# A change to a kernel

A Trainium2 kernel in raw Bass. Each change is traced through the code before it is run; then its result is given, and at the end why.

## The inputs

The reference program's inputs, by name, type and shape:

~~~text
L0_attn_a_x: float32 [8, 512, 256]
L0_attn_a_w_attn: float32 [768, 256]
L0_attn_a_b_attn: float32 [768]
L0_attn_a_w_proj: float32 [256, 256]
L0_attn_a_b_proj: float32 [256]
L0_attn_a_w_assign: float32 [64, 256]
L0_attn_b_w_qkv: float32 [256, 768]
L0_attn_b_w_proj: float32 [256, 256]
L0_ffn_router_w: float32 [8, 256]
L0_ffn_router_b: float32 [8]
L0_ffn_expert_w: float32 [8, 256, 256]
L0_ffn_expert_b: float32 [8, 256]
~~~

## The kernel

This version passes the check below. Parts that the changes do not touch are left out, as marked.

~~~python
import concourse.bass as bass
from concourse import mybir
# ... lines 3 to 8 stand in the diff
P = 128
B, T, C = 8, 512, 256
H, HD = 16, 16
# ... lines 12 to 17 stand in the diff
            if 0 <= n + ahead < B:
                body(item, n + ahead, (n + ahead) % 2)
    partial(-2)
    partial(-1)
    with eng.Fori(0, B // 2 - 1) as j:
        for par in range(2):
            for ahead, item in step:
                body(item, j * 2 + (par + ahead), (par + ahead) % 2)
    partial(B - 2)
    partial(B - 1)
# ... lines 28 to 30 left out
class Uses:
    def __init__(self, banks, full, empty, names):
        self.banks, self.full, self.empty, self.names = banks, full, empty, names
# ... lines 34 to 37 left out
    def claim(self, pe, n, name):
        b, k = self.at(name)
        pe.wait_ge(self.empty[b], n * self.per[b] + (k + 1))
        return self.banks[b]
    def filled(self, ins, name):
        ins.then_inc(self.full[self.at(name)[0]], 1)
    def filled_bank(self, eng, n, name):
        b, k = self.at(name)
        eng.wait_ge(self.full[b], n * self.per[b] + (k + 1))
        return self.banks[b]
    def emptied(self, ins, name):
        ins.then_inc(self.empty[self.at(name)[0]], 1)
    def brought_out(self, eng, n, names, claimed=None):
        for b in range(len(self.banks)):
            ks = [self.at(x)[1] for x in names if self.at(x)[0] == b]
            if ks and (claimed is None or self.at(claimed)[0] != b):
                eng.wait_ge(self.empty[b], n * self.per[b] + (max(ks) + 2))
def first_stats(nc, dve, X, stats, s_x, s_stats):
    for b in range(B):
        dve.wait_ge(s_x[b], 16)
        for t in range(b * NT, (b + 1) * NT):
            nc.vector.bn_stats(stats[:, t, :], X[:, t, :]).then_inc(s_stats, 1)
    dve.wait_ge(s_stats, B * NT)
def ln_rstd(nc, dve, stats, mean, rstd, scr, s_var, s_sqrt):
    me, mo = stats[:, :, 1], stats[:, :, 4]
    half, dif, var, std = (scr[:, i, :] for i in range(4))
    tt = nc.vector.tensor_tensor
    tt(out=half, in0=me, in1=mo, op=ALU.add).then_inc(s_var, 1)
    tt(out=dif, in0=me, in1=mo, op=ALU.subtract).then_inc(s_var, 1)
    tt(out=var, in0=stats[:, :, 2], in1=stats[:, :, 5], op=ALU.add).then_inc(s_var, 1)
    dve.wait_ge(s_var, 3)
    nc.vector.tensor_scalar(mean[:], half, 0.5, None, ALU.mult).then_inc(s_var, 1)
    nc.vector.tensor_scalar(var, var, 1.0 / C, EPS, ALU.mult, ALU.add).then_inc(s_var, 1)
    nc.vector.tensor_scalar(dif, dif, 0.5, None, ALU.mult).then_inc(s_var, 1)
    dve.wait_ge(s_var, 6)
    tt(out=half, in0=dif, in1=dif, op=ALU.mult).then_inc(s_var, 1)
    dve.wait_ge(s_var, 7)
    tt(out=var, in0=var, in1=half, op=ALU.add).then_inc(s_var, 1)
    dve.wait_ge(s_sqrt, 1)
    nc.vector.reciprocal(rstd[:], std).then_inc(s_var, 1)
    dve.wait_ge(s_var, 9)
    tt(out=half, in0=rstd[:], in1=rstd[:], op=ALU.mult).then_inc(s_var, 1)
    dve.wait_ge(s_var, 10)
    tt(out=half, in0=half, in1=var, op=ALU.mult).then_inc(s_var, 1)
    dve.wait_ge(s_var, 11)
    nc.vector.tensor_scalar(half, half, -0.5, 1.5, ALU.mult, ALU.add).then_inc(s_var, 1)
    dve.wait_ge(s_var, 12)
    tt(out=rstd[:], in0=rstd[:], in1=half, op=ALU.mult).then_inc(s_var, 1)
# ... lines 86 to 89 left out
def cluster_attention(nc, X, stats, ident, w, s_x, more_loads):
    with ExitStack() as ctx:
        sb = lambda name, shape, dt=fp32: ctx.enter_context(nc.sbuf_tensor("a_" + name, shape, dt))
        sem = lambda name: ctx.enter_context(nc.semaphore("a_" + name))
        GS = 64
        NCL = 64
# ... lines 96 to 109 left out
        tabq = sb("tabq", [P, GS])
        tabk = sb("tabk", [P, T])
        tabc = sb("tabc", [P, H8, NCL])
        own16 = sb("own16", [P, 32])
        mask = sb("mask", [P, NT, KEYS])
        rstd = sb("rstd", [P, B * NT])
        mean = sb("mean", [P, B * NT])
        scr = sb("scr", [P, 4, B * NT])
        xn = sb("xn", [P, NT, C])
        xT = sb("xT", [P, 2, T])
# ... lines 120 to 122 left out
        lmax = sb("lmax", [NT, 16])
# ... lines 124 to 134 left out
        V = [sb(f"V{e}", [P, 2, NT, H, DV]) for e in range(2)]
# ... lines 136 to 141 left out
        bank = [ctx.enter_context(nc.psum_tensor(f"a_bank{i}", [P, 512], fp32)) for i in range(8)]
        S, TB, O, PB, MB = bank[0:2], bank[2:4], bank[4], bank[5:7], bank[7]
        PREP = ["xn", "lg", "xT0", "xT1", "lgT", "q0", "lexp", "k0", "k1", "lsum", "wT", "q1", "xb", "v0", "xbT",
# ... lines 145 to 148 left out
        STEP, prep = [], list(PREP)
# ... lines 150 to 163 left out
        s_zero = sem("zeroed")
        s_stats, s_var = sem("first_stats"), sem("variance")
        s_sqrt = sem("sqrt_done")
        s_xn = sem("xn_ready")
# ... lines 168 to 188 left out
        block = ctx.enter_context(nc.Block())
        @block.sync
        def _(sp):
# ... lines 192 to 217 left out
        def _(pool):
            nc.gpsimd.memset(bdK[:], 0.0).then_inc(s_zero, 1)
            for e in range(2):
                last = nc.gpsimd.memset(V[e][:], 1.0)
            last.then_inc(s_zero, 1)
            pool.wait_ge(s_zero, 2)
            pool.wait_ge(s_const, LOADS)
            def body(item, n, par):
                if item == "xn":
                    pool.wait_ge(s_xn, (n + 1) * NT)
                    xb = X[:, bass.ds(n * NT, NT), :]
                    nc.gpsimd.tensor_tensor(out=xb, in0=xb, in1=bp[:].unsqueeze(1).broadcast_to([P, NT, C]),
                                            op=ALU.add).then_inc(s_bias, 1)
                    pool.wait_ge(s_bias, n + 1)
                    pool.nop(nofuse=True)
                elif item.startswith("score"):
                    u = int(item[5:])
                    pool.wait_ge(s_max, n * UNITS + (u + 1))
                    nc.gpsimd.tensor_tensor(
                        out=pr[:, u % RING], in0=pr[:, u % RING],
                        in1=smax[:, u % RING, :].unsqueeze(2).broadcast_to([P, HQ, KEYS]),
                        op=ALU.subtract).then_inc(s_sh, 1)
                    pool.wait_ge(s_sh, n * UNITS + (u + 1))
                    pool.nop(nofuse=True)
            steps(pool, STEP, body)
# ... lines 243 to 349 left out
        def _(act):
            ln_sqrt(nc, act, scr, s_var, s_sqrt)
            def body(item, n, par):
# ... lines 353 to 370 left out
                elif item == "vcl":
                    pre.brought_out(act, n, ["ckv"])
                    for e, r in ((0, 64), (1, 0)):
                        nc.scalar.activation(
                            V[e][r:r + 64, par, :, :, 0:HD],
                            cvb[r:r + 64, :].rearrange("p (h d) -> p h d", h=H).unsqueeze(1)
                            .broadcast_to([64, NT, H, HD]), ACT.Copy).then_inc(s_vc, 1)
# ... lines 378 to 382 left out
                elif item.startswith("turn"):
# ... lines 384 to 386 left out
                    nc.scalar.activation(pT[:, u % 2], TB[u % 2][:].rearrange("p (h q) -> p h q", h=HQ),
                                         ACT.Copy).then_inc(s_pT, 1)
# ... lines 389 to 394 left out
        def _(pe):
            mm = nc.tensor.matmul
# ... lines 397 to 399 left out
            pe.wait_ge(s_zero, 2)
            def body(item, n, par):
# ... lines 402 to 406 left out
                if item in ("xT0", "xT1"):
                    kc = int(item[2])
                    for t in range(NT):
                        if kc == 0:
                            pe.wait_ge(s_xn, n * NT + (t + 1))
# ... lines 412 to 487 left out
                elif item.startswith("yT"):
                    t = int(item[2:])
                    pe.wait_ge(s_y, n * NT + (t + 1))
                    for kc in range(2):
                        last = nc.tensor.transpose(gb[:, kc * P:(kc + 1) * P], y[:, t % 2, kc * P:(kc + 1) * P],
                                                   ident[:])
                elif item.startswith("pj"):
                    t = int(item[2:])
                    for kc in range(2):
                        last = mm(gb[:, 0:C], yT[:, t % 2, kc, :], wpT[:, kc, :], start=(kc == 0), stop=(kc == 1))
                if item in pre.names:
                    pre.filled(last, item)
# ... lines 500 to 647 stand in the diff
            for use in USES:
# ... lines 649 to 687 stand in the diff
        sem = lambda name: ctx.enter_context(nc.semaphore("b_" + name))
        M = 64
        HH, H8 = 2, 8
        NS = H // 2
        AW = M + HD
        ITERS = 6
        GROUPS = [(0, 4), (4, 8)]
        NA = NT * HH
        RING = 5
        wq, wp, hmask, bones = weights.tensors
        rstd = sb("rstd", [P, B * NT])
        mean = sb("mean", [P, B * NT])
        scr = sb("scr", [P, 4, B * NT])
        xn = sb("xn", [P, NT, C])
        xT = sb("xT", [P, 2, T])
# ... lines 703 to 725 left out
        pc = sb("pc", [P, 2, T])
# ... lines 727 to 732 left out
        bank = [ctx.enter_context(nc.psum_tensor(f"b_bank{i}", [P, 512], fp32)) for i in range(8)]
        EARLY, LATE, I = bank[0:4], bank[4:6], bank[6:8]
        PREP = ["xn", "xT0", "xT1", "q0", "k0", "q1", "k1", "v0", "v1", "S20", "S21"]
# ... lines 736 to 744 left out
        STEP = []
# ... lines 746 to 748 left out
        for k, item in enumerate(inverse):
# ... lines 750 to 758 left out
        s_zero, s_var, s_sqrt = sem("zeroed"), sem("variance"), sem("sqrt_done")
        s_xn = sem("xn_ready")
# ... lines 761 to 785 left out
        def step(n, i, gr):
            return n * (ITERS * len(GROUPS)) + (i * len(GROUPS) + gr + 1)
        block = ctx.enter_context(nc.Block())
        @block.gpsimd
        def _(pool):
            for z in (bdK2, zbd, klm, rbd):
                nc.gpsimd.memset(z[:], 0.0).then_inc(s_zero, 1)
            pool.wait_ge(s_zero, 4)
            def heads(x):
                return x.rearrange("p (h m) -> p h m", m=M)
            def body(item, n, par):
                if item[:2] == "sa":
                    u = int(item[2:])
                    late.brought_out(pool, n, [item])
                    pool.wait_ge(s_amax, n * NA + (u + 1))
                    p = heads(pa[:, u % RING])
                    nc.gpsimd.tensor_tensor(out=p, in0=p, in1=amax[:, u % RING].unsqueeze(2).broadcast_to([P, H8, M]),
                                            op=ALU.subtract).then_inc(s_asub, 1)
                    pool.wait_ge(s_asub, n * NA + (u + 1))
                    pool.nop(nofuse=True)
                elif item[:2] == "na":
                    u = int(item[2:])
                    pool.wait_ge(s_asum, n * (2 * NA) + (2 * u + 2))
                    p = heads(pa[:, u % RING])
                    nc.gpsimd.tensor_tensor(out=p, in0=p,
                                            in1=asum[:, u % RING, 1].unsqueeze(2).broadcast_to([P, H8, M]),
                                            op=ALU.mult).then_inc(s_norm, 1)
                    pool.wait_ge(s_norm, n * NA + (u + 1))
                    pool.nop(nofuse=True)
            steps(pool, STEP, body)
        @block.vector
        def _(dve):
# ... lines 818 to 822 left out
            def body(item, n, par):
                if item == "xn":
                    for t in range(NT):
                        tt = n * NT + t
# ... lines 827 to 863 left out
                elif item in ("d0", "d1"):
                    j = int(item[1])
                    gb = early.filled_bank(dve, n, item)
                    early.emptied(V.tensor_reduce(out=dmax[:, 4 * j:4 * j + 4],
                                                  in_=gb[:].rearrange("p (s m) -> p s m", m=P),
                                                  axis=AX.X, op=ALU.max), item)
# ... lines 870 to 897 left out
                elif item[:2] == "sa":
                    u = int(item[2:])
                    gb = late.filled_bank(dve, n, item)
                    V.tensor_reduce(out=amax[:, u % RING], in_=gb[:].rearrange("p (h m) -> p h m", m=M),
                                    axis=AX.X, op=ALU.max).then_inc(s_amax, 1)
# ... lines 903 to 952 left out
        def _(act):
            ln_sqrt(nc, act, scr, s_var, s_sqrt)
            A = nc.scalar.activation
            def body(item, n, par):
# ... lines 957 to 1027 left out
        def _(pe):
            mm = nc.tensor.matmul
# ... lines 1030 to 1033 left out
            def body(item, n, par):
                use = early if item in early.names else late if item in late.names else None
                gb = use.claim(pe, n, item) if use else None
                last = None
                if item[:2] == "xT":
                    kc = int(item[2])
                    for t in range(NT):
                        if kc == 0:
                            pe.wait_ge(s_xn, n * NT + (t + 1))
# ... lines 1043 to 1102 left out
                elif item[0] == "R":
# ... lines 1104 to 1106 left out
                    if i > 0:
                        pe.wait_ge(s_aw, step(n, i - 1, gr))
# ... lines 1109 to 1113 left out
                elif item[0] == "N":
                    i, gr = int(item[1]), int(item[3])
                    a, b = GROUPS[gr]
                    pe.wait_ge(s_tm, step(n, i, gr))
# ... lines 1118 to 1127 left out
                elif item == "Z":
                    pe.wait_ge(s_aw, step(n, ITERS - 1, len(GROUPS) - 1))
# ... lines 1130 to 1149 left out
class Weights:
    def __init__(self, nc, ctx, label, parts):
        self.tensors = [ctx.enter_context(nc.sbuf_tensor(f"{label}_{name}", shape, fp32)) for name, shape, _ in parts]
        self.loaded = ctx.enter_context(nc.semaphore(f"{label}_loaded"))
        self.loads = []
        for dst, (_, _, src) in zip(self.tensors, parts):
            if isinstance(src, list):
                self.loads += [(dst[:, i], s) for i, s in enumerate(src)]
            else:
                self.loads.append((dst[:], src))
        self.all = 16 * len(self.loads)
    def load(self, sp):
        for dst, src in self.loads:
            sp.dma_start(dst, src).then_inc(self.loaded, 16)
def expert_weights(nc, ctx, w):
    return Weights(nc, ctx, "experts", [
# ... lines 1166 to 1178 stand in the diff
        @block.sync
        def _(sp):
            xv = x.rearrange("b (t p) c -> b p t c", p=P)
            for b in range(B):
# ... lines 1183 to 1188 stand in the diff
                                    pattern=[[-1, P]], channel_multiplier=1).then_inc(s_id, 1)
            pool.wait_ge(s_id, 2)
def build(nc, w, out):
    with ExitStack() as ctx:
        X = ctx.enter_context(nc.sbuf_tensor("X", [P, B * NT, C], fp32))
# ... lines 1194 to 1206 stand in the diff
    gs, ncl, per = 64, 64, 8
    pos = np.arange(ncl + gs, dtype=np.float32)[:, None]
    div = np.exp(np.arange(0, HD, 2, dtype=np.float32) * np.float32(-math.log(10000.0) / HD))
    ang = (pos * div).astype(np.float32)
    S = np.stack([np.sin(ang), np.cos(ang)], axis=-1).reshape(ncl + gs, HD).astype(np.float32)
    order = np.array([d // 2 + (HD // 2) * (d % 2) for d in range(HD)])
    R = S[:, order]
    dims = np.arange(P) % HD
    tabq = R[:gs][:, dims].T
    posk = (np.arange(T) // gs) * per + np.arange(T) % gs
    tabk = R[posk][:, dims].T
    tabc = R[:ncl][:, dims].T[:, None, :] * (np.arange(P)[:, None] // HD == np.arange(8)[None])[:, :, None]
    own16 = (np.arange(P)[:, None] // per == np.arange(32)[None]).astype(np.float32)
    row = np.arange(P)
    g = 2 * np.arange(NT)[None, :] + (row // gs)[:, None]
    col = np.arange(2 * gs)
    local = (col // gs)[None, :] == (row // gs)[:, None]
    seen = np.where(local[:, None, :], (col % gs)[None, None, :] <= (row % gs)[:, None, None],
                    (col % gs)[None, None, :] < (g * per)[:, :, None])
# ... lines 1226 to 1234 stand in the diff
    i = {k: np.asarray(v) for k, v in i.items()}
    return {"x": c(i["L0_attn_a_x"]),
            "a_w_attnT": c(i["L0_attn_a_w_attn"].T), "a_w_projT": c(i["L0_attn_a_w_proj"].T),
            "a_b_attn": c(i["L0_attn_a_b_attn"]), "a_bqk": c(i["L0_attn_a_b_attn"][:2 * C].reshape(4, P).T),
# ... lines 1239 to 1245 stand in the diff
    nc = bacc.Bacc("TRN2", target_bir_lowering=False, num_devices=1)
    arrays = {**_layout(inputs), **_tables()}
    w = {n: nc.dram_tensor(f"in_{n}", a.shape, mybir.dt.from_np(a.dtype), kind="ExternalInput").ap()
         for n, a in arrays.items()}
    out = nc.dram_tensor("out", (B, T, C), fp32, kind="ExternalOutput").ap()
    build(nc, w, out)
    r = run(nc, [{f"in_{n}": a for n, a in arrays.items()}], core_ids=[0])
    return r.results[0]["out"]
~~~

## The check

Each version is built for the chip and then run in the instruction-level simulator with its race detector on. The run must end, and the outputs must be finite and agree with the reference within bounds. A version can fail by a data race, a semaphore race, a deadlock, NaN or inf, wrong values, a read of memory that it has not written, or a refusal by the build. The simulator fills memory that was never written with NaN and refuses most reads of bytes that still belong to an earlier tile. The race detector takes semaphore waits and drains, with what follows from them, as order. Queue order serves between TensorE's matmuls and transposes, except in the row-tile case below; on another engine it does not order a compute instruction's write after an earlier compute instruction's read, whatever the distance. It also counts as data races, when nothing orders them, two engines on one PSUM bank and 32-partition quadrant, reads included; two matmuls from different row tiles of one tiling mode into one bank and quadrant; and two Pool instructions in which different Q7 cores both read or both write the same 16 partitions, the cores being counted from each operand's start partition. A wait on an engine's compute instruction covers its earlier compute instructions. Most reads of SBUF or PSUM bytes last written under another tensor's name are refused, padding included.

## Change 1, to the kernel above

~~~diff
--- before.py
+++ after.py
@@ -3,6 +3,7 @@
 from contextlib import ExitStack
 fp32 = mybir.dt.float32
 bf16 = mybir.dt.bfloat16
+i32 = mybir.dt.int32
 ALU = mybir.AluOpType
 ACT = mybir.ActivationFunctionType
 AX = mybir.AxisListType
@@ -12,6 +13,9 @@
 NT = T // P
 E = 8
 EPS = 1e-5
+GROUPS = 2
+CHUNK = 4
+SLOTS = (B * T // GROUPS + E * (P - 1)) // P
 def steps(eng, step, body):
     def partial(n):
         for ahead, item in step:
@@ -500,148 +504,267 @@
                 elif item in out.names:
                     out.filled(last, item)
             steps(pe, STEP, body)
-def moe_ffn(nc, X, stats, ident, weights, phase, more_loads, out):
+def moe_sorted(nc, X, stats, ident, weights, sorting, scratch, phase, more_loads, out):
     with ExitStack() as ctx:
         sb = lambda name, shape, dt=fp32: ctx.enter_context(nc.sbuf_tensor(f"f{phase}_" + name, shape, dt))
         sem = lambda name: ctx.enter_context(nc.semaphore(f"f{phase}_" + name))
-        rw, rb, ew, eb, rank = weights.tensors
+        rw, rb, ew, ebd, rank = weights.tensors
+        below, ones, thresholds, before, slots = sorting.tensors
+        xs, ys, s_clean = scratch
+        TG = B * NT // GROUPS
+        NB = B // GROUPS
+        CHUNKS = [(a, min(a + CHUNK, SLOTS)) for a in range(0, SLOTS, CHUNK)]
+        PAD = TG // 2
+        BACK = 6
+        SHIFTS = [1 << i for i in range((TG - 1).bit_length())]
         rstd = sb("rstd", [P, B * NT])
         mean = sb("mean", [P, B * NT])
         scr = sb("scr", [P, 4, B * NT])
-        xn = sb("xn", [P, NT, C])
+        rows = sb("rows", [P, B * NT, C])
         xT = sb("xT", [P, 2, 2, T])
-        lg = sb("lg", [P, NT, E])
-        lmax = sb("lmax", [P, NT])
-        sh = sb("sh", [P, NT, E])
-        ex = sb("ex", [P, NT, E])
-        first = sb("first", [P, NT, E])
-        wt = sb("wt", [P, NT])
-        best = sb("best", [P, NT])
-        coef = sb("coef", [P, 2, NT, E])
-        coefT = sb("coefT", [E, 2, NT, P])
-        acc = sb("acc", [P, 2, C])
+        lg = sb("lg", [P, TG, E])
+        lmax = sb("lmax", [P, TG])
+        ex = sb("ex", [P, TG, E])
+        best = sb("best", [P, TG])
+        chosen = sb("chosen", [P, GROUPS, TG, E])
+        winv = sb("winv", [P, GROUPS, TG])
+        coef = sb("coef", [P, TG, E])
+        coefT = sb("coefT", [P, GROUPS, P])
+        run = sb("run", [P, 2, PAD + TG, E])
+        total = sb("total", [P, E])
+        above = sb("above", [P, E, TG])
+        ntiles = sb("ntiles", [P, E])
+        lower = sb("lower", [P, E, E])
+        start = sb("start", [P, E])
+        base = sb("base", [P, E])
+        place = sb("place", [P, TG, E])
+        posf = sb("posf", [P, TG])
+        pos = sb("pos", [P, B * NT], i32)
+        owner = sb("owner", [P, SLOTS, E])
+        ownf = sb("ownf", [P, SLOTS])
+        own = sb("own", [P, GROUPS, SLOTS], i32)
+        xg = sb("xg", [P, 2, CHUNK, C])
+        xgT = sb("xgT", [P, 3, 2, P])
+        yg = sb("yg", [P, 2, CHUNK, C])
         bank = [ctx.enter_context(nc.psum_tensor(f"f{phase}_bank{i}", [P, 512], fp32)) for i in range(8)]
-        XB, LG, BI, Y = bank[0:2], bank[2], bank[3], bank[4:8]
         s_var, s_sqrt = sem("variance"), sem("sqrt_done")
+        s_pad = sem("run_padded")
         s_xn = sem("xn_ready")
-        s_out = sem("x_stored")
         s_route = sem("route_steps")
         s_ex = sem("exp_done")
-        s_acc = sem("pair_begun")
-        beside = {(0, 0): ["xn"], (0, 2): ["xT0"], (1, 0): ["xT1"], (1, 2): ["lg"], (1, 3): ["shift"],
-                  (2, 1): ["exp", "first"], (2, 3): ["coef"], (3, 1): ["cT"]}
-        STEP = []
-        for t in range(NT):
-            STEP.append((0, f"b{t}"))
-            for j in range(4):
-                STEP.append((0, f"y{t}.{j}"))
-                STEP += [(1, x) for x in beside.get((t, j), [])]
+        s_total = sem("row_totals")
+        s_sort = sem("sort_steps")
+        s_own = sem("slot_owners")
+        s_sent = [sem(f"rows_sent{g}") for g in range(GROUPS)]
+        s_fetch = [sem(f"chunk_fetched{i}") for i in range(2)]
+        s_stored = [sem(f"chunk_stored{i}") for i in range(2)]
+        s_back = [sem(f"row_back{i}") for i in range(BACK)]
+        s_x = sem("x_done")
+        s_out = sem("x_stored")
         def uses(banks, label, names):
             return Uses(banks, [sem(f"{label}_full{i}") for i in range(len(banks))],
                         [sem(f"{label}_empty{i}") for i in range(len(banks))], names)
-        turned = uses(XB, "turned", ["xT0", "xT1"])
-        routed = uses([LG], "routed", ["lg", "cT"])
-        biased = uses([BI], "biased", [f"b{t}" for t in range(NT)])
-        pairs = uses(Y, "pair", [f"y{t}.{j}" for t in range(NT) for j in range(4)])
-        USES = (turned, routed, biased, pairs)
-        ROUTE = 9
+        route = [x for n in range(B) for x in (f"x{n}.0", f"x{n}.1")]
+        turn = [f"t{g}.{j}" for g in range(GROUPS) for j in range(SLOTS)]
+        turned = uses(bank[0:2], "turned", route + turn)
+        routed = uses([bank[2]], "routed", [f"lg{n}" for n in range(B)])
+        sorted_ = uses([bank[3]], "sorted", [x for g in range(GROUPS) for x in (f"rk{g}", f"cT{g}")])
+        biased = uses(bank[4:6], "biased", [f"b{g}.{q}" for g in range(GROUPS) for q in range(TG // 2)])
+        results = uses(bank[6:8], "result", [f"y{g}.{j}" for g in range(GROUPS) for j in range(SLOTS)])
+        USES = (turned, routed, sorted_, biased, results)
+        ROUTE, SORT = 9, 11 + len(SHIFTS)
+        RUN = (len(SHIFTS)) % 2
         block = ctx.enter_context(nc.Block())
         @block.sync
         def _(sp):
             more_loads(sp)
+            for g in range(GROUPS):
+                sp.wait_ge(s_sent[g], 16 * TG)
+                for c, (a, b) in enumerate(CHUNKS):
+                    k = g * len(CHUNKS) + c
+                    if k >= 2:
+                        pg, pc = divmod(k - 2, len(CHUNKS))
+                        turned.filled_bank(sp, 0, f"t{pg}.{CHUNKS[pc][1] - 1}")
+                        if CHUNKS[pc][1] - CHUNKS[pc][0] > 1:
+                            turned.filled_bank(sp, 0, f"t{pg}.{CHUNKS[pc][1] - 2}")
+                    sp.dma_start(xg[:, k % 2, 0:b - a, :],
+                                 xs[g][a:b].rearrange("s p c -> p s c")).then_inc(s_fetch[k % 2], 16)
             if out is not None:
                 ov = out.rearrange("b (t p) c -> b p t c", p=P)
-                for b in range(B):
-                    pairs.brought_out(sp, b, [f"y{NT - 1}.3"])
-                    sp.dma_start(ov[b], X[:, b * NT:(b + 1) * NT, :]).then_inc(s_out, 16)
+                for n in range(B):
+                    sp.wait_ge(s_x, (n + 1) * NT)
+                    sp.dma_start(ov[n], X[:, n * NT:(n + 1) * NT, :]).then_inc(s_out, 16)
                 sp.wait_ge(s_out, 16 * B)
+        @block.gpsimd
+        def _(pool):
+            nc.gpsimd.memset(run[:, :, 0:PAD, :], 0.0).then_inc(s_pad, 1)
+            pool.wait_ge(s_clean, 16 * GROUPS)
+            for g in range(GROUPS):
+                pool.wait_ge(s_sort, g * SORT + SORT - 2)
+                for t in range(g * TG, (g + 1) * TG):
+                    nc.gpsimd.indirect_dma_start(
+                        out=xs[g].rearrange("s p c -> (s p) c"),
+                        out_offset=bass.IndirectOffsetOnAxis(ap=pos[:, t:t + 1], axis=0),
+                        in_=rows[:, t, :], in_offset=None).then_inc(s_sent[g], 16)
+            for g in range(GROUPS):
+                for k in range((g + 1) * len(CHUNKS) - 2, (g + 1) * len(CHUNKS)):
+                    pool.wait_ge(s_stored[k % 2], 16 * (k // 2 + 1))
+                for t in range(g * TG, (g + 1) * TG):
+                    if t >= BACK:
+                        pool.wait_ge(s_x, t - BACK + 1)
+                    nc.gpsimd.indirect_dma_start(
+                        out=rows[:, t, :], out_offset=None, in_=ys[g].rearrange("s p c -> (s p) c"),
+                        in_offset=bass.IndirectOffsetOnAxis(ap=pos[:, t:t + 1], axis=0)).then_inc(s_back[t % BACK], 16)
         @block.vector
         def _(dve):
             ln_rstd(nc, dve, stats, mean, rstd, scr, s_var, s_sqrt)
             dve.wait_ge(weights.loaded, weights.all)
+            dve.wait_ge(sorting.loaded, sorting.all)
+            dve.wait_ge(s_pad, 1)
             V = nc.vector
-            TTE = [P, NT, E]
-            def body(item, n, par):
-                def steps_from(first):
-                    count = [first]
-                    def step(ins):
-                        ins.then_inc(s_route, 1)
-                        count[0] += 1
-                        dve.wait_ge(s_route, n * ROUTE + count[0])
-                    return step
-                if item == "xn":
-                    for t in range(NT):
-                        tt = n * NT + t
-                        V.tensor_scalar(xn[:, t, :], X[:, bass.ds(tt, 1), :], mean[:, bass.ds(tt, 1)],
-                                        rstd[:, bass.ds(tt, 1)], ALU.subtract, ALU.mult).then_inc(s_xn, 1)
-                elif item == "shift":
-                    gb = routed.filled_bank(dve, n, "lg")
-                    step = steps_from(0)
-                    V.tensor_tensor(out=lg[:], in0=gb[:, 0:NT * E].rearrange("p (t e) -> p t e", e=E),
-                                    in1=rb[:].unsqueeze(1).broadcast_to(TTE), op=ALU.add)\
-                     .then_inc(routed.empty[0], 1)
-                    routed.brought_out(dve, n, ["lg"])
-                    step(V.tensor_reduce(out=lmax[:], in_=lg[:], axis=AX.X, op=ALU.max))
-                    step(V.tensor_tensor(out=sh[:], in0=lg[:], in1=lmax[:].unsqueeze(2).broadcast_to(TTE),
-                                         op=ALU.subtract))
-                elif item == "first":
-                    step = steps_from(2)
-                    step(V.tensor_scalar(first[:], sh[:], 0.0, None, ALU.is_ge))
-                    step(V.tensor_tensor(out=first[:], in0=first[:], in1=rank[:].unsqueeze(1).broadcast_to(TTE),
-                                         op=ALU.mult))
-                    step(V.tensor_reduce(out=best[:], in_=first[:], axis=AX.X, op=ALU.max))
-                    step(V.tensor_tensor(out=first[:], in0=first[:], in1=best[:].unsqueeze(2).broadcast_to(TTE),
-                                         op=ALU.is_equal))
-                elif item == "coef":
-                    dve.wait_ge(s_ex, n + 1)
-                    step = steps_from(6)
-                    step(V.tensor_reduce(out=wt[:], in_=ex[:], axis=AX.X, op=ALU.add))
-                    step(V.reciprocal(best[:], wt[:]))
-                    step(V.tensor_tensor(out=coef[:, par], in0=first[:],
-                                         in1=best[:].unsqueeze(2).broadcast_to(TTE), op=ALU.mult))
-                elif item == "cT":
-                    gb = routed.filled_bank(dve, n, item)
-                    routed.emptied(V.tensor_copy(coefT[:, par], gb[0:E, :].rearrange("e (t p) -> e t p", t=NT)),
-                                   item)
-                elif item[0] == "b":
-                    t = int(item[1])
-                    gb = biased.filled_bank(dve, n, item)
-                    x = X[:, bass.ds(n * NT + t, 1), :]
-                    biased.emptied(V.tensor_tensor(out=acc[:, t % 2].unsqueeze(1), in0=x,
-                                                   in1=gb[:, 0:C].unsqueeze(1), op=ALU.add), item)
-                elif item[0] == "y":
-                    t, j = int(item[1]), int(item[3])
-                    a = acc[:, t % 2]
-                    gb = pairs.filled_bank(dve, n, item)
-                    if j == 0:
-                        biased.brought_out(dve, n, [f"b{t}"])
-                    else:
-                        pairs.brought_out(dve, n, [f"y{t}.{j - 1}"])
-                    V.scalar_tensor_tensor(out=a, in0=gb[:, 0:C], scalar=coef[:, par, t, 2 * j:2 * j + 1], in1=a,
-                                           op0=ALU.mult, op1=ALU.add).then_inc(s_acc, 1)
-                    dve.wait_ge(s_acc, n * (4 * NT) + (4 * t + j + 1))
-                    x = X[:, bass.ds(n * NT + t, 1), :]
-                    if j == 3:
-                        dve.nop(nofuse=True)
-                    pairs.emptied(V.scalar_tensor_tensor(
-                        out=(x.squeeze(1) if j == 3 else a), in0=gb[:, C:2 * C],
-                        scalar=coef[:, par, t, 2 * j + 1:2 * j + 2], in1=a, op0=ALU.mult, op1=ALU.add), item)
-                    if j == 3:
-                        pairs.brought_out(dve, n, [item])
-                        dve.nop(nofuse=True)
-                        V.bn_stats(stats[:, bass.ds(n * NT + t, 1), :], x)
-            steps(dve, STEP, body)
+            tt = V.tensor_tensor
+            def route(g):
+                for n in range(g * NB, (g + 1) * NB):
+                    for t in range(n * NT, (n + 1) * NT):
+                        V.tensor_scalar(rows[:, t, :], X[:, t, :], mean[:, t:t + 1], rstd[:, t:t + 1],
+                                        ALU.subtract, ALU.mult).then_inc(s_xn, 1)
+                    if n > g * NB:
+                        logits(g, n - 1)
+                logits(g, (g + 1) * NB - 1)
+            def logits(g, n):
+                gb = routed.filled_bank(dve, 0, f"lg{n}")
+                a = (n - g * NB) * NT
+                if a == 0 and g > 0:
+                    dve.wait_ge(s_ex, g)
+                routed.emptied(tt(out=lg[:, a:a + NT, :], in0=gb[:, 0:NT * E].rearrange("p (t e) -> p t e", e=E),
+                                  in1=rb[:].unsqueeze(1).broadcast_to([P, NT, E]), op=ALU.add), f"lg{n}")
+            def choose(g):
+                TTE = [P, TG, E]
+                k = g * ROUTE
+                first = chosen[:, g]
+                routed.brought_out(dve, 0, [f"lg{(g + 1) * NB - 1}"])
+                V.tensor_reduce(out=lmax[:], in_=lg[:], axis=AX.X, op=ALU.max).then_inc(s_route, 1)
+                dve.wait_ge(s_route, k + 1)
+                tt(out=lg[:], in0=lg[:], in1=lmax[:].unsqueeze(2).broadcast_to(TTE), op=ALU.subtract).then_inc(s_route, 1)
+                dve.wait_ge(s_route, k + 2)
+                V.tensor_scalar(first, lg[:], 0.0, None, ALU.is_ge).then_inc(s_route, 1)
+                dve.wait_ge(s_route, k + 3)
+                tt(out=first, in0=first, in1=rank[:].unsqueeze(1).broadcast_to(TTE), op=ALU.mult).then_inc(s_route, 1)
+                dve.wait_ge(s_route, k + 4)
+                V.tensor_reduce(out=best[:], in_=first, axis=AX.X, op=ALU.max).then_inc(s_route, 1)
+                dve.wait_ge(s_route, k + 5)
+                tt(out=first, in0=first, in1=best[:].unsqueeze(2).broadcast_to(TTE), op=ALU.is_equal).then_inc(s_route, 1)
+                dve.wait_ge(s_route, k + 6)
+            def sort(g):
+                first = chosen[:, g]
+                k = g * SORT
+                V.tensor_reduce(out=total[:], in_=first.rearrange("p t e -> p e t"), axis=AX.X, op=ALU.add)\
+                 .then_inc(s_total, 1)
+                V.tensor_copy(run[:, 0, PAD:PAD + TG, :], first).then_inc(s_sort, 1)
+                for i, d in enumerate(SHIFTS):
+                    dve.wait_ge(s_sort, k + 1 + i)
+                    tt(out=run[:, (i + 1) % 2, PAD:PAD + TG, :], in0=run[:, i % 2, PAD:PAD + TG, :],
+                       in1=run[:, i % 2, PAD - d:PAD + TG - d, :], op=ALU.add).then_inc(s_sort, 1)
+                k += 1 + len(SHIFTS)
+                gb = sorted_.filled_bank(dve, 0, f"rk{g}")
+                tt(out=above[:], in0=gb[:, E:2 * E].unsqueeze(2).broadcast_to([P, E, TG]),
+                   in1=thresholds[:, 0:TG].unsqueeze(1).broadcast_to([P, E, TG]), op=ALU.is_gt).then_inc(s_sort, 1)
+                dve.wait_ge(s_sort, k + 1)
+                V.tensor_reduce(out=ntiles[:], in_=above[:], axis=AX.X, op=ALU.add).then_inc(s_sort, 1)
+                dve.wait_ge(s_sort, k + 2)
+                tt(out=lower[:], in0=ntiles[:].unsqueeze(1).broadcast_to([P, E, E]), in1=before[:], op=ALU.mult)\
+                    .then_inc(s_sort, 1)
+                dve.wait_ge(s_sort, k + 3)
+                V.tensor_reduce(out=start[:], in_=lower[:], axis=AX.X, op=ALU.add).then_inc(s_sort, 1)
+                dve.wait_ge(s_sort, k + 4)
+                sorted_.emptied(V.scalar_tensor_tensor(out=base[:], in0=start[:], scalar=float(P), in1=gb[:, 0:E],
+                                                       op0=ALU.mult, op1=ALU.add), f"rk{g}")
+                sorted_.brought_out(dve, 0, [f"rk{g}"])
+                tt(out=place[:], in0=run[:, RUN, PAD - 1:PAD + TG - 1, :],
+                   in1=base[:].unsqueeze(1).broadcast_to([P, TG, E]), op=ALU.add).then_inc(s_sort, 1)
+                dve.wait_ge(s_sort, k + 5)
+                tt(out=place[:], in0=place[:], in1=first, op=ALU.mult).then_inc(s_sort, 1)
+                dve.wait_ge(s_sort, k + 6)
+                V.tensor_reduce(out=posf[:], in_=place[:], axis=AX.X, op=ALU.add).then_inc(s_sort, 1)
+                dve.wait_ge(s_sort, k + 7)
+                V.tensor_copy(pos[:, g * TG:(g + 1) * TG], posf[:]).then_inc(s_sort, 1)
+                tt(out=owner[:], in0=slots[:].unsqueeze(2).broadcast_to([P, SLOTS, E]),
+                   in1=start[:].unsqueeze(1).broadcast_to([P, SLOTS, E]), op=ALU.is_ge).then_inc(s_sort, 1)
+                dve.wait_ge(s_sort, k + 9)
+                V.tensor_reduce(out=ownf[:], in_=owner[:], axis=AX.X, op=ALU.add).then_inc(s_sort, 1)
+                dve.wait_ge(s_sort, k + 10)
+                V.tensor_scalar(own[:, g], ownf[:], 1.0, None, ALU.subtract).then_inc(s_own, 1)
+                k = g * ROUTE + 6
+                dve.wait_ge(s_ex, g + 1)
+                V.tensor_reduce(out=best[:], in_=ex[:], axis=AX.X, op=ALU.add).then_inc(s_route, 1)
+                dve.wait_ge(s_route, k + 1)
+                V.reciprocal(winv[:, g], best[:]).then_inc(s_route, 1)
+                dve.wait_ge(s_route, k + 2)
+                if g > 0:
+                    sorted_.filled_bank(dve, 0, f"cT{g - 1}")
+                tt(out=coef[:], in0=first, in1=winv[:, g].unsqueeze(2).broadcast_to([P, TG, E]), op=ALU.mult)\
+                    .then_inc(s_route, 1)
+            def bias(g):
+                for q in range(TG // 2):
+                    gb = biased.filled_bank(dve, 0, f"b{g}.{q}")
+                    x = X[:, g * TG + 2 * q:g * TG + 2 * q + 2, :]
+                    biased.emptied(tt(out=x, in0=x, in1=gb[:].rearrange("p (t c) -> p t c", t=2), op=ALU.add),
+                                   f"b{g}.{q}")
+            def combine(g):
+                biased.brought_out(dve, 0, [f"b{g}.{TG // 2 - 1}", f"b{g}.{TG // 2 - 2}"])
+                for t in range(g * TG, (g + 1) * TG):
+                    dve.wait_ge(s_back[t % BACK], 16 * (t // BACK + 1))
+                    V.scalar_tensor_tensor(out=X[:, t, :], in0=rows[:, t, :], scalar=winv[:, g, t - g * TG:t - g * TG + 1],
+                                           in1=X[:, t, :], op0=ALU.mult, op1=ALU.add).then_inc(s_x, 1)
+                    if out is None:
+                        dve.wait_ge(s_x, t + 1)
+                        V.bn_stats(stats[:, t, :], X[:, t, :])
+            for g in range(GROUPS):
+                route(g)
+                choose(g)
+                sort(g)
+            for g in range(GROUPS):
+                bias(g)
+            for g in range(GROUPS):
+                combine(g)
         @block.scalar
         def _(act):
             ln_sqrt(nc, act, scr, s_var, s_sqrt)
-            def body(item, n, par):
-                if item in ("xT0", "xT1"):
-                    turned.emptied(nc.scalar.activation(xT[:, par, int(item[2]), :],
-                                                        turned.filled_bank(act, n, item)[:], ACT.Copy), item)
-                elif item == "exp":
-                    act.wait_ge(s_route, n * ROUTE + 2)
-                    nc.scalar.activation(ex[:], sh[:], ACT.Exp).then_inc(s_ex, 1)
-            steps(act, STEP, body)
+            A = nc.scalar.activation
+            for g in range(GROUPS):
+                for n in range(g * NB, (g + 1) * NB):
+                    for kc in range(2):
+                        item = f"x{n}.{kc}"
+                        gb = turned.filled_bank(act, 0, item)
+                        if n >= 2:
+                            routed.filled_bank(act, 0, f"lg{n - 2}")
+                        turned.emptied(A(xT[:, n % 2, kc, :], gb[:], ACT.Copy), item)
+                act.wait_ge(s_route, g * ROUTE + 2)
+                A(ex[:], lg[:], ACT.Exp).then_inc(s_ex, 1)
+            for g in range(GROUPS):
+                gb = sorted_.filled_bank(act, 0, f"cT{g}")
+                sorted_.emptied(A(coefT[:, g, :], gb[:, 0:P], ACT.Copy), f"cT{g}")
+            for g in range(GROUPS):
+                for j in range(SLOTS + 1):
+                    if j < SLOTS:
+                        k = g * SLOTS + j
+                        gb = turned.filled_bank(act, 0, f"t{g}.{j}")
+                        if k >= 3:
+                            results.filled_bank(act, 0, f"y{(k - 3) // SLOTS}.{(k - 3) % SLOTS}")
+                        turned.emptied(A(xgT[:, k % 3], gb[:, 0:C].rearrange("p (k q) -> p k q", k=2), ACT.Copy),
+                                       f"t{g}.{j}")
+                    if j > 0:
+                        c = (j - 1) // CHUNK
+                        k = g * len(CHUNKS) + c
+                        gb = results.filled_bank(act, 0, f"y{g}.{j - 1}")
+                        if (j - 1) % CHUNK == 0 and k >= 2:
+                            act.wait_ge(s_stored[k % 2], 16 * (k // 2))
+                        results.emptied(A(yg[:, k % 2, (j - 1) % CHUNK, :], gb[:, 0:C], ACT.Copy), f"y{g}.{j - 1}")
+                        if j == SLOTS or j % CHUNK == 0:
+                            a, b = CHUNKS[c]
+                            results.brought_out(act, 0, [f"y{g}.{i}" for i in range(a, b)])
+                            act.dma_start(ys[g][a:b].rearrange("s p c -> p s c"), yg[:, k % 2, 0:b - a, :])\
+                               .then_inc(s_stored[k % 2], 16)
         @block.tensor
         def _(pe):
             mm = nc.tensor.matmul
@@ -649,39 +772,67 @@
                 for sm in use.empty:
                     pe.sem_inc(sm, 1)
             pe.wait_ge(weights.loaded, weights.all)
-            def body(item, n, par):
-                last = None
-                use = next((u for u in USES if item in u.names), None)
-                gb = use.claim(pe, n, item) if use else None
-                if item in ("xT0", "xT1"):
-                    kc = int(item[2])
-                    for t in range(NT):
-                        if kc == 0:
-                            pe.wait_ge(s_xn, n * NT + (t + 1))
-                        last = nc.tensor.transpose(gb[:, t * P:(t + 1) * P], xn[:, t, kc * P:(kc + 1) * P], ident[:])
-                elif item == "lg":
-                    turned.brought_out(pe, n, ["xT0", "xT1"])
-                    for t in range(NT):
-                        for kc in range(2):
-                            last = mm(gb[:, t * E:(t + 1) * E], xT[:, par, kc, t * P:(t + 1) * P], rw[:, kc, :],
-                                      start=(kc == 0), stop=(kc == 1))
-                elif item == "cT":
-                    pe.wait_ge(s_route, n * ROUTE + 9)
-                    for t in range(NT):
-                        last = nc.tensor.transpose(gb[0:E, t * P:(t + 1) * P], coef[:, par, t, :], ident[:])
-                elif item[0] == "b":
-                    t = int(item[1])
-                    if t == 0:
-                        routed.brought_out(pe, n, ["cT"])
-                    last = mm(gb[:, 0:C], coefT[:, par, t, :], eb[:], start=True, stop=True)
-                elif item[0] == "y":
-                    t, j = int(item[1]), int(item[3])
+            pe.wait_ge(sorting.loaded, sorting.all)
+            def logits(n):
+                turned.brought_out(pe, 0, [f"x{n}.0", f"x{n}.1"])
+                gb = routed.claim(pe, 0, f"lg{n}")
+                for t in range(NT):
                     for kc in range(2):
-                        last = mm(gb[:], xT[:, par, kc, t * P:(t + 1) * P], ew[:, kc, 2 * j:2 * j + 2, :],
+                        last = mm(gb[:, t * E:(t + 1) * E], xT[:, n % 2, kc, t * P:(t + 1) * P], rw[:, kc, :],
                                   start=(kc == 0), stop=(kc == 1))
-                if use:
-                    use.filled(last, item)
-            steps(pe, STEP, body)
+                routed.filled(last, f"lg{n}")
+            def turn(g, j):
+                k = g * len(CHUNKS) + j // CHUNK
+                if j % CHUNK == 0:
+                    pe.wait_ge(s_fetch[k % 2], 16 * (k // 2 + 1))
+                gb = turned.claim(pe, 0, f"t{g}.{j}")
+                for kc in range(2):
+                    last = nc.tensor.transpose(gb[:, kc * P:(kc + 1) * P], xg[:, k % 2, j % CHUNK, kc * P:(kc + 1) * P],
+                                               ident[:])
+                turned.filled(last, f"t{g}.{j}")
+            for g in range(GROUPS):
+                for n in range(g * NB, (g + 1) * NB):
+                    for kc in range(2):
+                        gb = turned.claim(pe, 0, f"x{n}.{kc}")
+                        for t in range(NT):
+                            if kc == 0:
+                                pe.wait_ge(s_xn, n * NT + t + 1)
+                            last = nc.tensor.transpose(gb[:, t * P:(t + 1) * P],
+                                                       rows[:, n * NT + t, kc * P:(kc + 1) * P], ident[:])
+                        turned.filled(last, f"x{n}.{kc}")
+                    if n > g * NB:
+                        logits(n - 1)
+                logits((g + 1) * NB - 1)
+                gb = sorted_.claim(pe, 0, f"rk{g}")
+                pe.wait_ge(s_total, g + 1)
+                mm(gb[:, 0:E], below[:], total[:], start=True, stop=True)
+                sorted_.filled(mm(gb[:, E:2 * E], ones[:], total[:], start=True, stop=True), f"rk{g}")
+                gb = sorted_.claim(pe, 0, f"cT{g}")
+                pe.wait_ge(s_route, (g + 1) * ROUTE)
+                sorted_.filled(nc.tensor.transpose(gb[:, 0:P], coef[:].rearrange("p t e -> p (t e)"), ident[:]), f"cT{g}")
+            for g in range(GROUPS):
+                for q in range(TG // 2):
+                    gb = biased.claim(pe, 0, f"b{g}.{q}")
+                    if q == 0:
+                        sorted_.brought_out(pe, 0, [f"cT{g}"])
+                    r = slice(32 * (q // 2), 32 * (q // 2) + 32)
+                    biased.filled(mm(gb[:], coefT[r, g, :], ebd[r, 2 * (q % 2):2 * (q % 2) + 2, :], start=True, stop=True),
+                                  f"b{g}.{q}")
+            for g in range(GROUPS):
+                pe.wait_ge(s_own, g + 1)
+                for j in range(2):
+                    turn(g, j)
+                for j in range(SLOTS):
+                    if j + 2 < SLOTS:
+                        turn(g, j + 2)
+                    k = g * SLOTS + j
+                    e = pe.value_load(own[0:1, g, j:j + 1], min_val=0, max_val=E - 1)
+                    gb = results.claim(pe, 0, f"y{g}.{j}")
+                    turned.brought_out(pe, 0, [f"t{g}.{j}"])
+                    for kc in range(2):
+                        last = mm(gb[:, 0:C], xgT[:, k % 3, kc, :], ew[:, kc, bass.ds(e, 1), :],
+                                  start=(kc == 0), stop=(kc == 1))
+                    results.filled(last, f"y{g}.{j}")
 def landmark_attention(nc, X, stats, ident, weights):
     with ExitStack() as ctx:
         sb = lambda name, shape, dt=fp32: ctx.enter_context(nc.sbuf_tensor("b_" + name, shape, dt))
@@ -1166,13 +1317,17 @@
         ("router", [P, 2, E], w["r_wT"].rearrange("(k p) e -> p k e", p=P)),
         ("router_bias", [P, E], w["r_b"].partition_broadcast(P)),
         ("w", [P, 2, E, C], [w["e_wT"][:, kc * P:(kc + 1) * P, :].rearrange("e p o -> p e o") for kc in range(2)]),
-        ("bias", [E, C], w["e_b"]), ("rank", [P, E], w["rank"])])
+        ("bias", [P, 4, C], w["e_bd"]), ("rank", [P, E], w["rank"])])
+def sorting_tables(nc, ctx, w):
+    return Weights(nc, ctx, "sorting", [
+        ("below", [P, P], w["below"]), ("ones", [P, P], w["ones"]), ("thresholds", [P, 32], w["thresholds"]),
+        ("before", [P, E, E], w["before"]), ("slots", [P, SLOTS], w["slots"])])
 def landmark_weights(nc, ctx, w):
     return Weights(nc, ctx, "landmarks", [
         ("qkv", [P, 2, 3 * C], w["b_w_qkv"].rearrange("(k p) n -> p k n", p=P)),
         ("proj", [P, 2, C], w["b_w_proj"].rearrange("(k p) n -> p k n", p=P)),
         ("head_mask", [P, 8], w["headmask"]), ("block_ones", [P, P], w["blockones"])])
-def begin(nc, x, X, ident, s_x):
+def begin(nc, x, X, ident, zero, s_x, s_zero):
     with ExitStack() as ctx:
         s_id = ctx.enter_context(nc.semaphore("identity"))
         block = ctx.enter_context(nc.Block())
@@ -1183,6 +1338,7 @@
                 sp.dma_start(X[:, b * NT:(b + 1) * NT, :], xv[b]).then_inc(s_x[b], 16)
         @block.gpsimd
         def _(pool):
+            nc.gpsimd.memset(zero[:], 0.0).then_inc(s_zero, 1)
             nc.gpsimd.memset(ident[:], 0.0).then_inc(s_id, 1)
             pool.wait_ge(s_id, 1)
             nc.gpsimd.affine_select(out=ident[:], in_=ident[:], compare_op=ALU.not_equal, fill=1.0, base=0,
@@ -1194,13 +1350,28 @@
         stats = ctx.enter_context(nc.sbuf_tensor("stats", [P, B * NT, 6], fp32))
         ident = ctx.enter_context(nc.sbuf_tensor("ident", [P, P], fp32))
         s_x = [ctx.enter_context(nc.semaphore(f"x_loaded{b}")) for b in range(B)]
-        begin(nc, w["x"], X, ident, s_x)
+        zero = ctx.enter_context(nc.sbuf_tensor("zero", [P, C], fp32))
+        s_zero = ctx.enter_context(nc.semaphore("zero_set"))
+        s_clean = ctx.enter_context(nc.semaphore("scratch_cleaned"))
+        begin(nc, w["x"], X, ident, zero, s_x, s_zero)
         experts = expert_weights(nc, ctx, w)
-        cluster_attention(nc, X, stats, ident, w, s_x, experts.load)
+        xs = [nc.dram_tensor(f"rows_sorted{g}", (SLOTS, P, C), fp32, kind="Internal").ap() for g in range(GROUPS)]
+        ys = [nc.dram_tensor(f"results_sorted{g}", (SLOTS, P, C), fp32, kind="Internal").ap() for g in range(GROUPS)]
+        def early_loads(sp):
+            experts.load(sp)
+            sp.wait_ge(s_zero, 1)
+            for g in range(GROUPS):
+                sp.dma_start(xs[g].rearrange("s p c -> p s c"), zero[:].unsqueeze(1).broadcast_to([P, SLOTS, C]))\
+                  .then_inc(s_clean, 16)
+        cluster_attention(nc, X, stats, ident, w, s_x, early_loads)
+        sorting = sorting_tables(nc, ctx, w)
         landmarks = landmark_weights(nc, ctx, w)
-        moe_ffn(nc, X, stats, ident, experts, 1, landmarks.load, None)
+        def later_loads(sp):
+            sorting.load(sp)
+            landmarks.load(sp)
+        moe_sorted(nc, X, stats, ident, experts, sorting, (xs, ys, s_clean), 1, later_loads, None)
         landmark_attention(nc, X, stats, ident, landmarks)
-        moe_ffn(nc, X, stats, ident, experts, 2, lambda sp: None, out)
+        moe_sorted(nc, X, stats, ident, experts, sorting, (xs, ys, s_clean), 2, lambda sp: None, out)
 def _tables():
     import math
     import numpy as np
@@ -1226,9 +1397,20 @@
     maska = np.where(seen, 0.0, -1e30)
     f = lambda a: np.ascontiguousarray(a, dtype=np.float32)
     rank = np.broadcast_to(E - np.arange(E), (P, E))
-    return {"rank": f(rank), "tabq": f(tabq), "tabk": f(tabk), "tabc": f(tabc), "own16": f(own16), "maska": f(maska),
+    e8 = np.arange(E)
+    return {"below": f(row[:, None] < row[None]), "ones": f(np.ones((P, P))),
+            "thresholds": f(np.broadcast_to(P * np.arange(32), (P, 32))),
+            "before": f(np.broadcast_to(e8[None] < e8[:, None], (P, E, E))),
+            "slots": f(np.broadcast_to(np.arange(SLOTS), (P, SLOTS))),
+            "rank": f(rank), "tabq": f(tabq), "tabk": f(tabk), "tabc": f(tabc), "own16": f(own16), "maska": f(maska),
             "headmask": f(np.arange(P)[:, None] // HD == np.arange(8)[None]),
             "blockones": f(np.arange(P)[:, None] // 64 == (np.arange(P)[None] // 64))}
+def _bias_blocks(b):
+    import numpy as np
+    out = np.zeros((4, 4, E, 4, C), dtype=b.dtype)
+    for t in range(4):
+        out[:, t, :, t] = b
+    return out.reshape(P, 4, C)
 def _layout(i):
     import numpy as np
     c = np.ascontiguousarray
@@ -1239,7 +1421,7 @@
             "a_b_proj": c(i["L0_attn_a_b_proj"]), "a_w_assign": c(i["L0_attn_a_w_assign"].repeat(8, axis=0)),
             "b_w_qkv": c(i["L0_attn_b_w_qkv"]), "b_w_proj": c(i["L0_attn_b_w_proj"]),
             "r_wT": c(i["L0_ffn_router_w"].T), "r_b": c(i["L0_ffn_router_b"]),
-            "e_wT": c(i["L0_ffn_expert_w"].transpose(0, 2, 1)), "e_b": c(i["L0_ffn_expert_b"])}
+            "e_wT": c(i["L0_ffn_expert_w"].transpose(0, 2, 1)), "e_bd": _bias_blocks(i["L0_ffn_expert_b"])}
 def kernel(**inputs):
     import concourse.bacc as bacc
     from concourse.bass_utils import run_bass_kernel_spmd as run
~~~

### Trace

1. The hunks, in order.
- Header: `i32`, `GROUPS = 2`, `CHUNK = 4`, and `SLOTS = (2048 + 1016) // 128 = 23`.
- `moe_ffn` becomes `moe_sorted`. New SBUF tiles are `rows`, `run`, `pos`, `own`, `xg`, `xgT`, `yg` and small ones. The banks are split 2/1/1/2/2, and semaphores are new for sort, scatter, fetch, store and gather.
- SP fetches chunks, Pool scatters and gathers, and DVE routes, sorts, biases and combines. ACT copies and stores, and PE uses a loaded expert index.
- Weights: block bias `[P, 4, C]`, and sorting tables.
- `begin` and `build`: a `zero` tile, DRAM `xs`/`ys`, and cleaning DMAs.
- Tables and layout: `below`, `ones`, `thresholds`, `before`, `slots`, `_bias_blocks`.

2. Constants. TG=16, NB=4, PAD=8, SHIFTS=[1,2,4,8], six chunks with the last being 20..23, SORT=15, RUN=0. Does `s_sort` count 15? Copy 1, shifts 5, above 6, ntiles 7, lower 8, start 9, place 10 and 11, posf 12, pos 13, owner 14, ownf 15. The waits k+1..k+10 with k=5 match. Pool waits for `SORT - 2` = 13, which is the `pos` copy; for group 1 it is 28. The counts agree.

3. Scan. Shift 8 reads columns 0..15 of buffer 1. Are the pads written? The memset covers both buffers' columns 0..7, and DVE waits on `s_pad`. The four shifts end in buffer 0, which is RUN. `place` reads from column 7, so the prefix is exclusive and starts at zero.

4. Positions. `below[row, col] = row < col` gives each partition the totals of lower partitions. `before[i, j] = j < i`, reduced over j, gives the start tile. Thresholds 0..1920 with `is_gt` give the ceiling of count/128, at most 16. The sum of tiles is at most 23, so positions stay below 2944. With ties from empty experts, `own` names the last expert whose start is not above the slot; unused tail slots get 7. Values stay in 0..7, inside `value_load`'s bounds, and positions are unique.

5. DVE reuse across groups. Is `ownf` overwritten in group 1 while `own` still reads it? `own` has no wait of its own, but `dve.wait_ge(s_route, k + 1)` on a later DVE instruction covers it. `lg` is rewritten after `s_ex` 1, and `coef` after `cT0` is filled. `ex` is rewritten by ACT after `s_route` 11, beyond the read counted as 7. `total` is rewritten after `rk0` has filled.

6. Routing between PE and ACT. ACT writes `xT[n % 2]` for n=2 after `lg0` filled, for n=4 after `lg2`, and for n=7 after `lg5`. PE issues `logits(n - 1)` after x{n}, so lg0 precedes x2. `rk1` needs `cT0` emptied, and ACT reaches that only after exp 1. That exp needs `s_route` 11 from `choose(1)`, which needs lg7, issued before `rk1`. There is no cycle.

7. Bias. Does q=0 (row tile 0) meet q=2 (row tile 32) in bank 4? `biased.claim` makes q=2 wait for DVE's emptying of q=0, which followed `filled`. Starts 0, 32, 64 and 96 are row positions the Trainium skill's tensor-engine page allows, and both operands use the same `r`. Row t*8+e of the transposed coefficients matches `out[:, t, :, t] = b`. For q=7, partitions 96..127 and sub-rows 2..3 give t=14,15. Output is 512 fp32, one bank.

8. Scatter. Pool waits `s_clean` 32 for both cleaning DMAs, then `pos`. The cleaning reads `zero` after `s_zero`. Sixteen scatters share `s_sent[g]`, but SP waits for the full 256. Could two scatters collide? Their rows are distinct by step 4, though every output AP spans all of `xs[g]`. If the detector took the whole AP, this would count as an unordered write pair. The actual rows are disjoint, so this stays a residual risk. The DMA page's warning about repeated scatter indices does not apply.

9. Fetch. k=2 waits for transposes t0.3 and t0.2, which finish reading chunk 0. k=6 waits for chunk 4's last two, and k=7 for t0.22 and t0.21. The next fetch on one semaphore is issued only after PE waited for the previous one and transposed it, so partial increments cannot mix. Padding rows were zeroed, so no NaN enters; in phase 2 they may hold older finite rows, whose results are never gathered.

10. Expert loop. Banks alternate through 16 route names and 46 turns. ACT's copy k waits y(k-3) before rewriting `xgT[k % 3]`. At j=0 PE has turned 0, 1 and 2, where turn 2 needs turn 0 emptied. ACT at j=1 copies turn 1, then awaits y0. At j=22 no further turn is issued, and ACT's j=23 trip takes y22. k=23, group 1's first, waits y20. `value_load` follows `s_own`. The flow drains.

11. Store and gather. ACT waits `s_stored[0]` 16 before rewriting `yg` for k=2, and 48 for k=6, so the Pool wait for 48 cannot be met by k=6 in place of k=4. Group 1 waits 96 on both. `brought_out` orders ACT's copies before its DMA. Gathers overwrite `rows`; each group's scatter finished before any fetch of that group, which leads to its stores. `s_back[t % 6]` is reused only after `s_x` reaches t-5, which includes row t-6 combined. For t=31 that is 26. No two in-flight gathers share a semaphore.

12. Combine and end. Both bias banks are waited on before X is read back, and `bn_stats` waits `s_x`. The output waits 4 rows per batch, last 32. Softmax weight multiplies both expert result and bias, so the arithmetic agrees. About 39 semaphores appear in this function. The phase's SBUF is near 125 KiB by the visible tiles. In cluster attention the growth is 4 KiB, and its total cannot be formed.

13. Weighing. No printed wait is short, no cycle was found, and the arithmetic closes. The riskiest new access is the set of unordered indirect writes to `xs[g]`, closed by the distinct `pos` values and by `sp.wait_ge(s_sent[g], 16 * TG)`. A pass is the forecast, with a conservative detector or builder limit as the remaining doubt.

Verdict before the run: it passes the check (chance of passing: 75 in 100).

### Result

The version passed the check. It also gave the right result on a Trainium2 chip.

## Why change 1 passed

A near version failed with a semaphore race:

~~~text
SemaphoreRace: Activation (I-5444) waits for semaphore $158 f1_results_stored0 >= 16, which can be met by Activation (I-5415) (incremented it to 16) and also by Activation (I-5438) (incremented it to 32): on hardware the wait may pass after either.
~~~

From that version to this one (the hunks that bear on the fault; 2 others are left out):

~~~diff
--- before.py
+++ after.py
@@ -553,12 +554,10 @@
         s_ex = sem("exp_done")
         s_total = sem("row_totals")
-        s_rank = sem("ranks_counted")
         s_sort = sem("sort_steps")
         s_own = sem("slot_owners")
-        s_coef = sem("coef_ready")
         s_sent = [sem(f"rows_sent{g}") for g in range(GROUPS)]
         s_fetch = [sem(f"chunk_fetched{i}") for i in range(2)]
-        s_stored = [sem(f"results_stored{g}") for g in range(GROUPS)]
-        s_back = [sem(f"row_back{i}") for i in range(TG)]
+        s_stored = [sem(f"chunk_stored{i}") for i in range(2)]
+        s_back = [sem(f"row_back{i}") for i in range(BACK)]
         s_x = sem("x_done")
         s_out = sem("x_stored")
@@ -609,9 +608,12 @@
                         in_=rows[:, t, :], in_offset=None).then_inc(s_sent[g], 16)
             for g in range(GROUPS):
-                pool.wait_ge(s_stored[g], 16 * len(CHUNKS))
+                for k in range((g + 1) * len(CHUNKS) - 2, (g + 1) * len(CHUNKS)):
+                    pool.wait_ge(s_stored[k % 2], 16 * (k // 2 + 1))
                 for t in range(g * TG, (g + 1) * TG):
+                    if t >= BACK:
+                        pool.wait_ge(s_x, t - BACK + 1)
                     nc.gpsimd.indirect_dma_start(
                         out=rows[:, t, :], out_offset=None, in_=ys[g].rearrange("s p c -> (s p) c"),
-                        in_offset=bass.IndirectOffsetOnAxis(ap=pos[:, t:t + 1], axis=0)).then_inc(s_back[t - g * TG], 16)
+                        in_offset=bass.IndirectOffsetOnAxis(ap=pos[:, t:t + 1], axis=0)).then_inc(s_back[t % BACK], 16)
         @block.vector
         def _(dve):
@@ -757,6 +759,5 @@
                         gb = results.filled_bank(act, 0, f"y{g}.{j - 1}")
                         if (j - 1) % CHUNK == 0 and k >= 2:
-                            pg, pc = divmod(k - 2, len(CHUNKS))
-                            act.wait_ge(s_stored[pg], 16 * (pc + 1))
+                            act.wait_ge(s_stored[k % 2], 16 * (k // 2))
                         results.emptied(A(yg[:, k % 2, (j - 1) % CHUNK, :], gb[:, 0:C], ACT.Copy), f"y{g}.{j - 1}")
                         if j == SLOTS or j % CHUNK == 0:
@@ -764,5 +765,5 @@
                             results.brought_out(act, 0, [f"y{g}.{i}" for i in range(a, b)])
                             act.dma_start(ys[g][a:b].rearrange("s p c -> p s c"), yg[:, k % 2, 0:b - a, :])\
-                               .then_inc(s_stored[g], 16)
+                               .then_inc(s_stored[k % 2], 16)
         @block.tensor
         def _(pe):
~~~

The easiest place to break is the reuse of `yg`, whose chunks leave by DMA in two alternating buffers. In the near version every store of a group raised `s_stored[g]`, and the copy of chunk 2 waited for `16 * (pc + 1)` = 16. The stores of chunks 0 and 1 could both be in flight then. The message shows that wait reachable at 16 and at 32; the two increments named are likely those two stores.

The deciding rule comes from the message and the Trainium skill's DMA page: when DMAs in flight share a semaphore, increments of the later one can fill the count for the earlier one. ACT could then rewrite `yg[:, 0]` while chunk 0 was still being read. That corruption is not run.

Here `.then_inc(s_stored[k % 2], 16)` gives each buffer its own semaphore. `act.wait_ge(s_stored[k % 2], 16 * (k // 2))` stands before the first copy of chunk k, hence before its store. The store of chunk k-2 has therefore landed, and one store per semaphore is in flight.

Pool's waits follow: 48 on both semaphores for group 0, 96 on both for group 1. Chunk 6 cannot stand in for chunk 4, since ACT waits for 48 before it stores chunk 6.

The trace in hindsight. The forecast was right. Step 11 decided it, with 16, 48 and 96 recounted correctly, though step 13 ranked the scatter as riskier.

Step 12 is false in "near 125 KiB". The phase's own tiles come to 69,172 bytes, about 67.6 KiB; with `X`, `stats`, `ident`, `zero` and the three weight sets the sum is 135,088 bytes, about 131.9 KiB, before padding.

Step 2 is false in "The waits k+1..k+10": there is no wait for k+8. The count of 15 stands.

The result settles step 8's doubt about the detector and whole output patterns, and step 13's doubt about a builder limit. Step 12 left the cluster attention total unformed.

To carry over. When DMA stores from alternating buffers signal completion and a wait asks for less than all of them, check that each store on that semaphore which the wait does not count is ordered after the wait, or after the increments that the wait counts.
